# A change to a kernel

A Trainium2 kernel in raw Bass. Each change is traced through the code before it is run; then its result is given, and at the end why.

## The inputs

From the reference program:

~~~python
kernel_name = 'mk_gnn_resnorm_d4_gnn_r32_1283e8'
~~~

The reference program's inputs, by name, type and shape:

~~~text
x: float32 [50000, 128]
src: int32 [25000]
dst: int32 [25000]
edge_attr_16: float32 [25000, 16]
edge_type_8: int32 [25000]
edge_weight: float32 [25000]
edge_weight1: float32 [25000, 1]
L0_gnn_Wl0: float32 [128, 128]
L0_gnn_bl0: float32 [128]
L0_gnn_Wr0: float32 [128, 128]
L0_gnn_Wl1: float32 [128, 128]
L0_gnn_bl1: float32 [128]
L0_gnn_Wr1: float32 [128, 128]
L0_gnn_Wl2: float32 [128, 128]
L0_gnn_bl2: float32 [128]
L0_gnn_Wr2: float32 [128, 128]
L1_gnn_bond_W: float32 [16, 128]
L1_gnn_bond_b: float32 [128]
L1_gnn_eps: float32 [1]
L1_gnn_W1: float32 [128, 256]
L1_gnn_b1: float32 [256]
L1_gnn_W2: float32 [256, 128]
L1_gnn_b2: float32 [128]
L2_gnn_t: float32 [128]
L2_gnn_W1: float32 [128, 128]
L2_gnn_b1: float32 [128]
L2_gnn_g1: float32 [128]
L2_gnn_be1: float32 [128]
L2_gnn_W2: float32 [128, 128]
L2_gnn_b2: float32 [128]
L2_gnn_g2: float32 [128]
L2_gnn_be2: float32 [128]
L2_gnn_Wt: float32 [128, 128]
L2_gnn_bt: float32 [128]
L3_gnn_W1: float32 [8, 128, 128]
L3_gnn_loop_w1: float32 [128, 128]
L3_gnn_b1: float32 [128]
L3_gnn_W2: float32 [8, 128, 128]
L3_gnn_loop_w2: float32 [128, 128]
L3_gnn_b2: float32 [128]
~~~

## The kernel

This version passes the check below. Parts that the changes do not touch are left out, as marked.

~~~python
from contextlib import ExitStack
import concourse.bass as bass
from concourse import mybir
F32 = mybir.dt.float32
F16 = mybir.dt.float16
I32 = mybir.dt.int32
U16 = mybir.dt.uint16
ALU = mybir.AluOpType
ACT = mybir.ActivationFunctionType
AX = mybir.AxisListType
P = 128
N, E, D = 50000, 25000, 128
TILES = -(-E // P)
LAST = E - (TILES - 1) * P
BATCH = 7
BATCHES = TILES // BATCH
RING = 4
# ... lines 18 to 26 left out
EVERY = 3
GROUP = 2
MORE = 2
AHEAD = RING - 1
# ... lines 31 to 35 left out
TURNS = BATCHES // RING
EPS = 1e-5
assert TILES % BATCH == 0 and BATCHES % RING == 0 and TILES % 2 == 0
SAGE, GIN, GCN, RGCN = "sage", "gin", "gcn", "rgcn"
class Round:
    def __init__(self, kind, layer, source, out, res=None, relu=False, norm=False):
        self.kind, self.layer, self.source, self.out = kind, layer, source, out
        self.res, self.relu, self.norm = res, relu, norm
class Counted:
    def __init__(self, semaphore, base):
        self.semaphore, self.base = semaphore, base
class StepSemaphores:
# ... lines 48 to 52 left out
    def __init__(self, shared, totals, part, rel):
        def one(name, total, used=True):
            at = Counted(shared[name], totals[name])
# ... lines 56 to 61 left out
        self.batch_in = one("taken", 0 if rel else BATCHES + gin)
        self.hi_done = one("high", (1 + rel) * BATCHES)
        self.lo_done = one("low", (1 + rel) * BATCHES)
# ... lines 65 to 101 left out
ROUNDS = [
    Round(SAGE, 0, "x", "s1", relu=True),
    Round(SAGE, 1, "s1", "s2", relu=True),
    Round(SAGE, 2, "s2", "x1", res="x", norm=True),
    Round(GIN, 0, "x1", "x2", res="x1", norm=True),
    Round(GCN, 1, "s1", "s2", relu=True, norm=True),
    Round(GCN, 2, "s2", "x3", res="x2", relu=True, norm=True),
# ... lines 109 to 112 left out
def part_of(rd):
    return {(SAGE, 0): 0, (SAGE, 1): 1, (SAGE, 2): 2, (RGCN, 1): 1, (RGCN, 2): 2, (GIN, 0): 3, (GCN, 1): 4, (GCN, 2): 5}[rd.kind, rd.layer]
def build_gnn(nc, A, out_ap, rounds=ROUNDS):
    ctx = ExitStack()
    with ctx:
# ... lines 118 to 121 left out
        def sem(name):
            return ctx.enter_context(nc.semaphore(name))
# ... lines 124 to 128 left out
        for name in ("s1", "s2", "x1", "x2", "x3"):
            dram[name] = nc.dram_tensor(f"node_{name}", (N, D), F32, kind="Internal").ap()
        type_dram = nc.dram_tensor("type_scratch", (BATCHES, BATCH * P), F16, kind="Internal").ap()
        dinv_dram = nc.dram_tensor("dinv_scratch", (NHALF, HALF), F32, kind="Internal").ap()
        raw = sb("raw", [P, RING * BATCH, D])
        msg = sb("msg", [P, TILES, 2 * D], F16)
# ... lines 135 to 140 left out
        type_in = sb("type_in", [P, RING, BATCH * P], F16)
        ecol = sb("ecol", [P, TILES, 4], F16)
        onehot = sb("onehot", [P, 2 * EVERY + MORE * GROUP, HALF], F16)
# ... lines 144 to 164 left out
        place = sb("place", [P, NHALF * EVERY])
# ... lines 166 to 195 left out
        before, diag = (edge_v[:, k, :] for k in range(2))
# ... lines 197 to 220 left out
        p_dense = ps("p_dense", [P, 2, HALF])
# ... lines 222 to 224 left out
        type_rows = msg[0:HT, 0:2, 0:P]
        related = (p_edge[:, :], p_tr[:, :])
        embedded = (p_edge[:, :], p_tr[:, :])
        QUARTERS = ((0, 4), (4, BATCH))
# ... lines 229 to 241 left out
        pads_set = sem("pads_set")
        edges_in = sem("edges_in")
        iotas = sem("iotas")
        dve_prep = sem("dve_prep")
        prep_to_pe = sem("prep_to_pe")
        pe_prep = sem("pe_prep")
        rows_ready = sem("rows_ready")
        rows_stored = sem("rows_stored")
        dinv_turned, dinv_copied, dinv_stored = sem("dinv_turned"), sem("dinv_copied"), sem("dinv_stored")
        lists_in = sem("lists_in")
        types_ready = sem("types_ready")
        types_stored = sem("types_stored")
# ... lines 254 to 266 stand in the diff
        per_batch = [BATCH + (rd.kind in (GIN, RGCN)) for rd in rounds]
        landed_before = [TURNS * sum(per_batch[:r]) for r in range(len(rounds))]
        def round_weights(rd):
            def rep(name):
                return A[name].partition_broadcast(P)
            if rd.kind == GIN:
                out = [(w[:, q, :], A["L1_gnn_W1"][:, q * D:(q + 1) * D]) for q in range(2)]
                out += [(w[:, 2 + q, :], A["L1_gnn_W2"][q * P:(q + 1) * P, :]) for q in range(2)]
                out += [(bias[:, :], rep("L1_gnn_b2")), (b1_col[:, :], A["L1_gnn_b1"]),
                        (one_eps[:, :], rep("L1_gnn_eps"))]
                return out
            if rd.kind == GCN:
# ... lines 279 to 288 left out
        sage_weights = [(w[:, j, :], A[f"L0_gnn_{name}"]) for j, name in enumerate(
            ("Wl0", "Wr0", "Wl1", "Wr1", "Wl2", "Wr2"))]
        sage_weights += [(sage_bias[:, k:k + 1], A[f"L0_gnn_bl{k}"].rearrange("(p o) -> p o", o=1)) for k in range(3)]
        sage_weights_in = sem("sage_weights_in")
# ... lines 293 to 295 left out
        bond_in = sem("bond_in")
        shared = {name: sem(name) for name in StepSemaphores.NAMES}
        shared.update({f"{name}{a}": sem(f"{name}{a}") for name in StepSemaphores.PAIRS for a in range(2)})
        totals = dict.fromkeys(shared, 0)
        S = [StepSemaphores(shared, totals, part_of(rd), rd.kind == RGCN) for rd in rounds]
        weights_in = sem("weights_in")
        weights_of = [16 * len(round_weights(rd)) if rd.kind != SAGE else 0 for rd in rounds]
        R = [RoundSemaphores(weights_in, sum(weights_of[:r]), sem(f"oh_ready{r}"), sem(f"oh_used{r}"))
             for r in range(len(rounds))]
# ... lines 305 to 312 left out
                entries, engines=[kind], min_val=0, max_val=(1 << 31) - 1,
                skip_runtime_bounds_check_because="entries that the setup computes and clamps")[1]
        def group_of(eng, word):
            return eng.snap((word & (WORD - 1)).with_bounds(min_val=0, max_val=WORD - 1))
        def tile_in(eng, word):
            return eng.snap(((word >> 16) & 255).with_bounds(min_val=0, max_val=TILES - EVERY))
        def batch_in_word(eng, word):
            return eng.snap(((word >> 24) & 31).with_bounds(min_val=0, max_val=BATCHES))
        def tile_of(t0, i0, i, j):
            return (t0 + (i - i0) * GROUP + (EVERY + j)).with_bounds(min_val=0, max_val=TILES - 1)
        def ring_place(i, j):
# ... lines 324 to 330 stand in the diff
            if isinstance(semaphore, Counted):
                semaphore, value = semaphore.semaphore, value + semaphore.base
            eng.wait_ge(semaphore, value)
            eng.sem_inc(passed, 1)
        def tile_ap(buf, t, lo=None, hi=None):
            s = buf[:, bass.ds(t, 1), :] if lo is None else buf[:, bass.ds(t, 1), lo:hi]
            return flat(s)
        def half_of(it, a):
            return (0 if isinstance(it, int) and it == NPAIR - 1 else it * (-PAIR) + TOP) + a * HALF
        def half_rows(d, it, a):
            return d[bass.ds(half_of(it, a), HALF), :].rearrange("(p b) d -> p (b d)", b=ROWS)
# ... lines 342 to 349 left out
        def wait(eng, counted, value):
            if not isinstance(value, int) or value > 0:
                eng.wait_ge(counted.semaphore, value + counted.base)
        def run_steps(eng, step, end=NPAIR - 1, begin=2, extra=1):
            for it in range(begin):
                step(it)
            with eng.Fori(begin, end) as it:
                step(it)
            for it in range(end, NPAIR + extra):
                step(it)
        def all_stored(eng, r):
            for counted_ in S[r].stored + (S[r].scaled_stored if rounds[r].kind == GIN else []) + (
                    S[r].feature_stored if part_of(rounds[r]) == 5 else []):
                wait(eng, counted_, 16 * NPAIR)
        def pair_list(eng, kind, row):
            first, second, third = packed(words[0:1, bass.ds(row, 3)], kind)
            i1 = group_of(eng, second)
            return ((tile_in(eng, first), group_of(eng, first), i1),
                    (tile_in(eng, second), i1, group_of(eng, third), tile_in(eng, third))), (first, second, third)
        def later_list(eng, kind, row):
            items, (first, second, third) = pair_list(eng, kind, row)
            return (batch_in_word(eng, second), batch_in_word(eng, first), batch_in_word(eng, third)), items
        def odd_list(eng, kind, row):
            items, (first, second, third) = pair_list(eng, kind, row)
            return (batch_in_word(eng, second), batch_in_word(eng, first)), items
        def single_list(eng, kind, row):
            first, second = packed(words[0:1, bass.ds(row, 2)], kind)
            return tile_in(eng, first), group_of(eng, first), group_of(eng, second)
# ... lines 378 to 390 stand in the diff
            return end
        block = ctx.enter_context(nc.Block())
        @block.sync
        def _(sp):
            sp.wait_ge(pads_set, 1)
            for name, buf in edge_arrays:
                sp.dma_start(buf[:, :], A[name]).then_inc(edges_in, 16)
            flat_dst = A["dst_flat"]
            sp.dma_start(dst_rows[:, 0, :], flat_dst[0:HT * P].rearrange("(p e) -> p e", e=P)).then_inc(edges_in, 16)
            sp.dma_start(dst_rows[0:HT - 1, 1, :],
                         flat_dst[HT * P:(TILES - 1) * P].rearrange("(p e) -> p e", e=P)).then_inc(edges_in, 16)
# ... lines 402 to 410 left out
            def sage(r, rd, k):
# ... lines 412 to 456 left out
                def next_weights():
                    if r + 1 == len(rounds) or rounds[r + 1].kind == SAGE:
# ... lines 459 to 462 left out
                    for dst_ap, src_ap in round_weights(rounds[r + 1]):
# ... lines 464 to 490 left out
                def step(it):
                    if k == 2 and rd.kind == SAGE:
# ... lines 493 to 534 left out
                if k == 2 and rd.kind == SAGE:
# ... lines 536 to 544 left out
                run_steps(sp, step, NPAIR - 2, begin=4 if k >= 4 else 2, extra=4 if k == 5 else 3 if k == 4 else 1)
# ... lines 546 to 552 left out
            for r, rd in enumerate(rounds):
# ... lines 554 to 556 left out
                if rd.kind == SAGE:
                    sage(r, rd, rd.layer)
                    continue
                sage(r, rd, part_of(rd))
            all_stored(sp, len(rounds) - 1)
        @block.gpsimd
        def _(pool):
            nc.gpsimd.iota(col_i[:, :], pattern=[[1, ROWS], [ROWS, P]], base=0, channel_multiplier=0).then_inc(iotas, 1)
            nc.gpsimd.iota(lane_i[:, :], pattern=[[1, 2 * P]], base=0, channel_multiplier=0).then_inc(iotas, 1)
            nc.gpsimd.iota(odd_i[:, :], pattern=[[2, NPAIR + 1], [4, 2]], base=-1, channel_multiplier=0).then_inc(iotas, 1)
            nc.gpsimd.iota(row_i[:, :], pattern=[[0, 1]], base=0, channel_multiplier=1).then_inc(iotas, 1)
# ... lines 568 to 582 stand in the diff
                               ).then_inc(gathered[0], 16)
                all_stored(pool, r - 1)
                def attributes(e):
                    wait(pool, q.emb_done, 2 * e)
                    pool.dma_start(attr_now[0:BATCH * DE, :], A["edge_attr_16"][e:e + 1, :, :].rearrange("o f e -> f (o e)")
                                   ).then_inc(gathered[e % RING], 16)
                def gather(e):
                    if e >= RING:
                        wait(pool, q.emb_used, 2 * (e - RING + 1) + 2)
# ... lines 592 to 598 stand in the diff
                    at = min(e, BATCHES - 1) * BATCH
                    share = ew1[:, at:at + BATCH].unsqueeze(2).to_broadcast([P, BATCH, D])
                    nc.gpsimd.tensor_tensor(edge_v[:, :, :], edge_v[:, :, :], share, ALU.mult
                                            ).then_inc(q.weighed.semaphore, 1)
                gather(0)
                hand_over(0)
                gather(1)
                for e in range(BATCHES + 1):
                    weigh(e)
                    if e + 1 < BATCHES:
                        attributes(e + 1)
                    if e + 2 < BATCHES:
                        gather(e + 2)
                    if e < BATCHES:
                        hand_over(e + 1)
            def sage(r, src_d, rel, weight):
                q = S[r]
                if rel:
# ... lines 617 to 623 stand in the diff
                                              ).then_inc(q.copied.semaphore, 1)
# ... lines 625 to 643 stand in the diff
                        pool.dma_start(type_in[:, e % RING, :], type_dram[e:e + 1, :].partition_broadcast(P)
                                       ).then_inc(gathered[e % RING], 16)
                    if e > 2:
                        hand_over(e - 1)
                    elif e < 2:
                        hand_over(e)
                hand_over(BATCHES - 1)
                if rel:
                    wait(pool, q.copied, BATCHES)
                    pool.sem_inc(q.copied.semaphore, 1)
            for r, rd in enumerate(rounds):
                s = R[r]
                src_d = dram[rd.source]
                if rd.kind == GIN:
                    gin_edges(r, src_d)
# ... lines 659 to 661 left out
                sage(r, src_d, int(rd.kind == RGCN), ew if rd.kind == GCN else inv_e)
        @block.scalar
        def _(act):
            PT = mybir.EngineType.Activation
            act.wait_ge(lists_in, 16)
            act.wait_ge(sage_weights_in, 16 * len(sage_weights))
            def sage(r, k, rel):
# ... lines 669 to 673 left out
                def batch(e):
                    if k == 3:
                        wait_apart(act, q.weighed, e + 1)
                        nc.scalar.activation(msg[:, bass.ds(e * BATCH, BATCH), 0:D], edge_v[:, :, :], ACT.Copy
                                             ).then_inc(q.hi_done.semaphore, 1)
                        gelu(e + 1)
                        return
                    if not rel:
                        wait_apart(act, q.batch_in, e + 1)
                    if rel:
                        for part, (j0, j1) in enumerate(QUARTERS):
                            wait_apart(act, q.masked_used, e * (2 * REL) + (REL * (part + 2)))
                            nc.scalar.activation(
                                msg[:, bass.ds(e * BATCH + j0, j1 - j0), 0:D],
                                related[part][:, 0:(j1 - j0) * D].rearrange("p (j d) -> p j d", d=D), ACT.Copy
                                ).then_inc(q.hi_done.semaphore, 1)
                        return
                    nc.scalar.activation(msg[:, bass.ds(e * BATCH, BATCH), 0:D],
                                         raw[:, bass.ds((e % RING) * BATCH, BATCH), :], ACT.Copy).then_inc(q.hi_done.semaphore, 1)
                def batches(it):
                    if rel or k == 3:
                        if exists(it + 1):
                            each_batch(act, *batch_list(act, PT, it + 1), batch)
                        return
                    if is_zero(it):
                        each_batch(act, *batch_list(act, PT, 1), batch)
                    if exists(it + 2):
                        each_batch(act, *batch_list(act, PT, it + 2), batch)
                def turn_copy(it, a):
# ... lines 703 to 706 left out
                    nc.scalar.activation(h_t[:, a, :], p_tr[:, :], ACT.Copy).then_inc(q.turn_copied.semaphore, 1)
                def sums_out(it, a):
# ... lines 709 to 712 left out
                    nc.scalar.activation(agg_t[:, a, :], p_agg[:, a, :], ACT.Copy).then_inc(q.feature_done.semaphore, 1)
# ... lines 714 to 732 left out
                def table_out(it, a):
# ... lines 734 to 737 left out
                    nc.scalar.activation(half_buf(o, a), (p_dense if rel else p_wide)[:, a, :], ACT.Copy).then_inc(q.rows_copied.semaphore, 1)
# ... lines 739 to 773 left out
                def scale_rows(it):
# ... lines 775 to 780 left out
                    for b in range(BLOCKS):
                        last = nc.scalar.activation(o[:, b, :], res_in[:, b, :], ACT.Copy,
# ... lines 783 to 789 left out
                def rows_turned(it, a):
                    if exists(it):
                        wait(act, q.turned, it * 2 + (a + 1))
                        wait(act, q.feature_stored[a], it * 16)
                        nc.scalar.activation(turned_rows[a], p_tr[:, :], ACT.Copy).then_inc(q.turn_copied.semaphore, 1)
# ... lines 795 to 805 left out
                def step(it):
# ... lines 807 to 837 left out
                        sums_out(it, 1)
                        hidden(it, 0)
                        deviation(it - 1)
                        sums_out(it + 1, 0)
                        normalise(it - 1, (0,))
                        hidden(it, 1)
                        normalise(it - 1, (1,))
                    else:
                        feature_out(it, 1)
                        deviation(it - 1)
                        feature_out(it + 1, 0)
# ... lines 849 to 861 stand in the diff
                    sums_out(0, 0)
                elif k < 3:
                    feature_out(0, 0)
                run_steps(act, step, begin=4 if k >= 4 else 2, extra=4 if k == 5 else 3 if k == 4 else 1)
            for r, rd in enumerate(rounds):
                s = R[r]
                if rd.kind == SAGE:
                    sage(r, rd.layer, False)
                    if rd.layer == 2:
                        act.wait_ge(deg_ready, 1)
                        nc.scalar.activation(dinv[:, :], dinv[:, :], ACT.Sqrt).then_inc(deg_root, 1)
# ... lines 873 to 876 left out
        def _(pe):
            PT = mybir.EngineType.PE
# ... lines 879 to 905 left out
            for k, (sums, which) in enumerate(((earlier_p, earlier_m), (later_p, later_m))):
# ... lines 907 to 913 left out
            def sage(r, k, rel):
# ... lines 915 to 929 left out
                def embed(e):
                    wait_apart(pe, q.batch_in, e + 1)
                    for part, (j0, j1) in enumerate(QUARTERS):
                        wait_apart(pe, q.emb_used, 2 * e + (part + 1))
                        nc.tensor.matmul(embedded[part][:, 0:(j1 - j0) * D], attr_now[0:BATCH * DE + 1, :],
                                         flat(bond[0:BATCH * DE + 1, j0:j1, :]), start=True, stop=True
                                         ).then_inc(q.emb_done.semaphore, 1)
                def batch(e):
# ... lines 938 to 940 left out
                    for part in range(2):
                        wait_apart(pe, q.lo_done, e * 2 + (part - 1))
                        products(e, part)
                        turn_edges(e + 1, part)
                def turn_edges(e, part):
                    if part == 0:
                        wait_apart(pe, q.copied, e + 1)
                    j0, j1 = QUARTERS[part]
                    for j in range(j0, j1):
                        last = nc.tensor.transpose(p_wide[:, part, (j - j0) * P:(j - j0 + 1) * P],
                                                   edge_v[:, j, :], ident[:, :])
                    last.then_inc(q.et_done.semaphore, 1)
                def products(e, part):
                    j0, j1 = QUARTERS[part]
                    for m in range(REL):
                        wait(pe, q.masked_done, e * (2 * REL) + (part * REL + m + 1))
                        for j in range(j1 - j0):
                            last = nc.tensor.matmul(
                                related[part][:, j * D:(j + 1) * D], masked[m][:, j * P:(j + 1) * P],
                                w[:, m, :], start=m == 0 and j == 0, stop=True, skip_group_check=True)
                        last.then_inc(q.masked_used.semaphore, 1)
                def item(a, t, slot, first):
                    oh = tile_ap(onehot, slot)
                    if k == 2 and not rel:
                        for b in range(4):
                            nc.tensor.matmul(p_dense[:, a, 4 * b:4 * b + 4],
                                             flat(onehot[:, bass.ds(slot, 1), b * P:(b + 1) * P]), tile_ap(ecol, t),
                                             start=first and b == 0, stop=True, skip_group_check=True)
                    nc.tensor.matmul(p_agg[:, a, :], tile_ap(msg, t, 0, D), oh, start=first, stop=True,
# ... lines 970 to 991 stand in the diff
                            last = nc.tensor.matmul(p_agg[:, a, b * P:(b + 1) * P], h_in[:, 4 * a + b, :],
                                                    scaled_ident if k == 3 else two_ident,
                                                    start=False, stop=True, skip_group_check=True)
                        last.then_inc(q.out_done.semaphore, 1)
                        return
                    if k:
                        wait(pe, q.loaded[a], it * 16 + 16)
                        nc.tensor.matmul(p_agg[:, a, :], w[:, REL if rel else 3 if k == 1 else 5, :], half_buf(h_in, a), start=False,
                                         stop=True, skip_group_check=True).then_inc(q.out_done.semaphore, 1)
                        return
                    wait(pe, q.loaded[a], it * 16 + 16)
                    wait(pe, q.turn_copied, it * 2 + a)
                    for b in range(4):
                        last = nc.tensor.transpose(p_tr[:, b * P:(b + 1) * P], h_in[:, 4 * a + b, :], ident[:, :])
                    last.then_inc(q.turned.semaphore, 1)
# ... lines 1007 to 1076 left out
                def step(it):
                    if exists(it + 1):
                        if k == 3:
                            these, (now, after) = odd_list(pe, PT, it * 2 + 1)
                        elif rel:
                            (e0, e1, e2), (now, after) = later_list(pe, PT, it * 2 + 1)
                            these = e1, e2
                        else:
                            now, after = pair_list(pe, PT, it * 2 + 1)[0]
                    elif exists(it):
                        now = single_list(pe, PT, it * 2 + 1)
                    if k == 3:
                        if exists(it + 1):
                            each_batch(pe, *these, batch)
                        if exists(it):
                            first_half(it, 1, now)
                        hidden(it, 0)
                        biased_rows(it - 1, 1)
                        if exists(it + 1):
                            wait_apart(pe, q.lo_done, these[1])
                            first_half(it + 1, 0, after)
# ... lines 1098 to 1100 left out
                    if k >= 4:
                        if exists(it):
                            first_half(it, 1, now)
# ... lines 1104 to 1108 left out
                        if exists(it + 1):
                            first_half(it + 1, 0, after)
# ... lines 1111 to 1114 left out
                    if exists(it):
                        first_half(it, 1, now)
# ... lines 1117 to 1121 left out
                    if exists(it + 1):
                        if rel:
                            wait_apart(pe, q.lo_done, these[0] * 2)
                        first_half(it + 1, 0, after)
                    if k == 0:
                        second_half(it, 1)
                        rows(it, 0)
                    else:
                        rows(it, 1)
                    if rel and exists(it + 2):
                        each_batch(pe, *these, batch)
                if rel:
                    for part in range(2):
                        turn_edges(0, part)
                if k == 3:
# ... lines 1137 to 1149 stand in the diff
            for r, rd in enumerate(rounds):
                s = R[r]
                if rd.kind == SAGE:
                    sage(r, rd.layer, False)
                    continue
                pe.wait_ge(s.weights_in, weights_of[r] + s.weights_before)
                if rd.kind == GCN and rd.layer == 1:
                    pe.wait_ge(const_pe, 1)
                    nc.tensor.matmul(p_wide[:, 0, 0:D], t_rep[:, :], w[:, 1, :], start=True, stop=True
                                     ).then_inc(const_used, 1)
                sage(r, part_of(rd), rd.kind == RGCN)
        @block.vector
        def _(dve):
            PT = mybir.EngineType.DVE
# ... lines 1164 to 1203 left out
            link(V.tensor_tensor(rest, ew[:, :], part[0], ALU.subtract))
            link(V.tensor_copy(part[1], rest))
            link(V.tensor_tensor(rest, rest, part[1], ALU.subtract))
# ... lines 1207 to 1231 left out
            link(V.tensor_scalar(first, first, float(TILES - EVERY), None, ALU.min))
            link(V.tensor_scalar(last1, first, float(EVERY), None, ALU.add))
            link(V.tensor_tensor(last1, last1, far, ALU.max))
            link(V.scalar_tensor_tensor(out=some, in0=last1, scalar=float(-EVERY), in1=first,
                                        op0=ALU.add, op1=ALU.subtract))
            link(V.tensor_scalar(o[g, 1, 0:GROUPS], colf[g, 0:GROUPS], float(GROUP), some, ALU.mult, ALU.is_lt))
            link(V.tensor_reduce(n_items[g, :], o[g, 1, 0:GROUPS], AX.X, ALU.add))
            link(V.tensor_scalar(some, n_items[g, :], float(-GROUP), float(TILES - EVERY), ALU.mult, ALU.add))
            link(V.tensor_tensor(first, first, some, ALU.min))
            link(V.tensor_scalar(last1, n_items[g, :], float(GROUP), float(EVERY), ALU.mult, ALU.add))
# ... lines 1242 to 1246 left out
            link(V.tensor_scalar(seen, colf[g, g], rowf[g, 0:1], 0.0, ALU.subtract, ALU.max))
# ... lines 1248 to 1310 left out
            def sage_round(r, k, rel):
                q, rounds_s = S[r], R[r]
                def embedded_sum(e):
                    wait_apart(dve, q.batch_in, e + 1)
                    for part, (j0, j1) in enumerate(QUARTERS):
                        wait_apart(dve, q.emb_done, 2 * e + (part + 1))
                        V.tensor_tensor(
                            edge_v[:, j0:j1, :], raw[:, bass.ds((e % RING) * BATCH + j0, j1 - j0), :],
                            embedded[part][:, 0:(j1 - j0) * D].rearrange("p (j d) -> p j d", d=D), ALU.add
                            ).then_inc(q.emb_used.semaphore, 1)
                def masks(e, part):
                    j0, j1 = QUARTERS[part]
                    wait_apart(dve, q.et_done, e * 2 + (part + 3))
                    cols = slice(0, (j1 - j0) * P)
                    for m in range(REL):
                        wait(dve, q.masked_used, e * (2 * REL) + (part * REL + m + 1))
                        V.scalar_tensor_tensor(
                            out=masked[m][:, cols],
                            in0=flat(type_in[:, bass.ds(e % RING, 1), j0 * P:j1 * P]), scalar=float(m),
                            in1=p_wide[:, part, cols], op0=ALU.is_equal, op1=ALU.mult
                            ).then_inc(q.masked_done.semaphore, 1)
                def low_part(e, part):
                    j0, j1 = QUARTERS[part]
                    wait(dve, q.hi_done, e * 2 + (part + 1))
                    V.tensor_tensor(msg[:, bass.ds(e * BATCH + j0, j1 - j0), D:2 * D],
                                    related[part][:, 0:(j1 - j0) * D].rearrange("p (j d) -> p j d", d=D),
                                    msg[:, bass.ds(e * BATCH + j0, j1 - j0), 0:D], ALU.subtract
                                    ).then_inc(q.lo_done.semaphore, 1)
                def batch(e):
                    if k == 3:
                        wait_apart(dve, q.hi_done, e + 1)
                        V.tensor_tensor(msg[:, bass.ds(e * BATCH, BATCH), D:2 * D], edge_v[:, :, :],
                                        msg[:, bass.ds(e * BATCH, BATCH), 0:D], ALU.subtract
                                        ).then_inc(q.lo_done.semaphore, 1)
                        wait_apart(dve, q.lo_done, e + 1)
# ... lines 1346 to 1353 left out
                    wait(dve, q.hi_done, e + 1)
                    V.tensor_tensor(msg[:, bass.ds(e * BATCH, BATCH), D:2 * D],
                                    raw[:, bass.ds((e % RING) * BATCH, BATCH), :],
                                    msg[:, bass.ds(e * BATCH, BATCH), 0:D], ALU.subtract).then_inc(q.lo_done.semaphore, 1)
                def compare(it, a, slot, t):
                    return V.tensor_scalar(tile_ap(onehot, slot), iota[:, :], dst_f[:, bass.ds(t, 1)],
                                           negbase[:, bass.ds(it * 2 + a, 1)], ALU.subtract, ALU.is_equal)
                def fixed(it, a):
                    if not exists(it):
                        return
                    wait(dve, q.out_done, it * 2 + (a - 1))
                    for j in range(EVERY):
                        last = V.tensor_scalar(tile_ap(onehot, EVERY * a + j), iota[:, :],
                                               place[:, bass.ds((it * 2 + a) * EVERY + j, 1)], None, ALU.is_equal)
                    last.then_inc(q.every_ready.semaphore, 1)
                def first_onehots(it, a, t0):
                    for j in range(EVERY):
                        last = compare(it, a, EVERY * a + j, (t0 + j).with_bounds(min_val=0, max_val=TILES - 1))
                    last.then_inc(q.every_ready.semaphore, 1)
                    V.tensor_scalar(place[:, bass.ds((it * 2 + a) * EVERY, EVERY)],
                                    dst_f[:, bass.ds(t0.with_bounds(min_val=0, max_val=TILES - EVERY), EVERY)],
                                    negbase[:, bass.ds(it * 2 + a, 1)], None, ALU.add)
                def more_onehots(it, a, these):
                    t0, i0, i1 = these
                    with dve.If(i0 < i1):
# ... lines 1379 to 1383 left out
                def next_items(it):
                    if not exists(it + 1):
                        if exists(it):
                            more_onehots(it, 1, single_list(dve, PT, it * 2 + 1))
                        return None, None, None
                    if exists(it + 2):
                        (e0, e1, e2), (now, after) = later_list(dve, PT, it * 2 + 1)
                        if is_zero(it):
                            each_batch(dve, e0, e1, batch)
                        ahead = (e1, e2)
                    else:
                        now, after = pair_list(dve, PT, it * 2 + 1)[0]
# ... lines 1396 to 1401 left out
                def batches_ahead(these):
                    if these:
                        each_batch(dve, *these, batch)
                def list_of(it):
                    if exists(it + 1):
                        return odd_list(dve, PT, it * 2 + 1)
                    if exists(it):
                        return None, (single_list(dve, PT, it * 2 + 1),)
                    return None, ()
                def take_in(these):
                    if these[0]:
                        each_batch(dve, *these[0], batch)
# ... lines 1414 to 1440 left out
                def statistics(it, a):
                    if k < 2 or not exists(it):
                        return
                    wait_apart(dve, q.rows_copied, it * 2 + (a + 1))
                    for b in range(4 * a, 4 * a + 4):
                        last = V.bn_stats(stats[0][:, b, :], tile_ap(v_ring, (it % 2) * BLOCKS + b))
                    last.then_inc(q.bn_done.semaphore, 1)
                    if a == 1:
                        wait_apart(dve, q.bn_done, it * 2 + 2)
                        for b in range(BLOCKS):
                            last = V.bn_aggr(mv[0][:, b, :], stats[0][:, b, :])
                        last.then_inc(q.var_done.semaphore, 1)
# ... lines 1453 to 1470 left out
                def wide(row):
                    return row[:, :].unsqueeze(1).to_broadcast([P, BLOCKS, D])
# ... lines 1473 to 1507 left out
                                           scalar=-1.0, in1=rstd[1][:, :], op0=ALU.mult, op1=ALU.mult
                                           ).then_inc(q.moved2.semaphore, 1)
                def first_gcn_step(it):
                    shift(it - 2)
                    these = list_of(it + 1)
                    scaled_sums(it + 1, 0)
                    take_in(these)
                    further(it + 1, 1, these)
                    fixed(it + 2, 0)
                    further(it + 2, 0, these)
# ... lines 1518 to 1525 stand in the diff
                    these = list_of(it + 1)
                    take_in(these)
                    further(it + 1, 1, these)
                    fixed(it + 2, 0)
                    further(it + 2, 0, these)
                    scaled_sums(it + 1, 1)
                    statistics(it, 0)
                    statistics(it, 1)
                    scale_and_move(it)
                    fixed(it + 2, 1)
# ... lines 1536 to 1538 left out
                def scale_rows(it):
# ... lines 1540 to 1544 left out
                    V.tensor_tensor(u[:, :, :], o[:, :, :],
                                    dinv[:, bass.ds(it * BLOCKS, BLOCKS)].unsqueeze(2).to_broadcast([P, BLOCKS, D]),
                                    ALU.mult).then_inc(q.scaled.semaphore, 1)
                def gin_step(it):
                    add(it, 0)
                    these = list_of(it + 1)
                    statistics(it, 0)
                    take_in(these)
                    further(it + 1, 1, these)
                    fixed(it + 2, 0)
                    further(it + 2, 0, these)
                    add(it, 1)
                    statistics(it, 1)
                    scale_rows(it - 1)
                    fixed(it + 2, 1)
                    scale_and_move(it)
                def mean_step(it):
# ... lines 1562 to 1570 stand in the diff
                    further(it + 1, 1, these)
                    degrees(it + 1, 0)
                    fixed(it + 2, 0)
                    further(it + 2, 0, these)
                def second_mean_step(it):
                    fixed(it + 1, 1)
                    these = list_of(it + 1)
                    take_in(these)
                    further(it + 1, 1, these)
                    fixed(it + 2, 0)
                    further(it + 2, 0, these)
                def first_relational_step(it):
                    fixed(it + 1, 1)
                    these = list_of(it + 1)
                    fixed(it + 2, 0)
                    take_in(these)
                    further(it + 1, 1, these)
                    further(it + 2, 0, these)
# ... lines 1589 to 1596 stand in the diff
                    scale_and_move(it)
                    add(it + 1, 0)
                    statistics(it + 1, 0)
                    fixed(it + 2, 1)
                def first_list_taken(these):
                    if rel:
                        fixed(1, 0)
                    take_in(these)
                    further(0, 1, these)
                    degrees(0, 0)
                    if not rel:
                        fixed(1, 0)
                    further(1, 0, these)
                    if k >= 4:
                        scaled_sums(0, 1)
                        fixed(1, 1)
                        if k == 5:
                            scaled_sums(1, 0)
                    elif k == 3:
                        fixed(1, 1)
                    elif rel and k == 2:
                        add(0, 0)
                        statistics(0, 0)
                        fixed(1, 1)
# ... lines 1621 to 1629 left out
                if not r:
                    now, after = pair_list(dve, PT, 0)[0]
                    first_onehots(0, 0, now[0])
                    first_onehots(0, 1, after[0])
                    early_batches(dve, PT, batch)
                    more_onehots(0, 0, now)
                    run_steps(dve, step)
                    return
                wait(dve, S[r - 1].out_done, NHALF)
                fixed(0, 0)
                fixed(0, 1)
                if k == 3:
# ... lines 1642 to 1654 stand in the diff
                first_list_taken(list_of(0))
                if rel:
                    turns, begin, extra = (first_relational_step, second_relational_step)[k - 1], 1, 1
                else:
                    turns, begin, extra = {1: (second_mean_step, 1, 1), 2: (mean_step, 2, 1), 3: (gin_step, 2, 1),
                                           4: (first_gcn_step, 2, 2), 5: (second_gcn_step, 2, 2)}[k]
                run_steps(dve, turns, end=NPAIR - 2, begin=begin, extra=extra)
            def exact_parts(row, parts):
                link(V.tensor_copy(part_half[0], row[0:3, :]))
                link(V.tensor_tensor(part_rest, row[0:3, :], part_half[0], ALU.subtract))
                link(V.tensor_copy(part_half[1], part_rest))
                link(V.tensor_tensor(part_rest, part_rest, part_half[1], ALU.subtract))
# ... lines 1667 to 1693 left out
            for r, rd in enumerate(rounds):
                s = R[r]
                if rd.kind == SAGE:
# ... lines 1697 to 1712 left out
def kernel(**inputs):
# ... lines 1714 to 1729 left out
    for name, a in inputs.items():
# ... lines 1731 to 1739 left out
    for name, a in laid.items():
# ... lines 1741 to 1745 left out
~~~

## The check

Each version is built for the chip and then run in the instruction-level simulator with its race detector on. The run must end, and the outputs must be finite and agree with the reference within bounds. A version can fail by a data race, a semaphore race, a deadlock, NaN or inf, wrong values, a read of memory that it has not written, or a refusal by the build. The simulator fills memory that was never written with NaN and refuses most reads of bytes that still belong to an earlier tile.

## Change 1, to the kernel above

~~~diff
--- before.py
+++ after.py
@@ -254,13 +254,6 @@
         inv_ready = sem("inv_ready")
         passed = sem("passed")
         gathered = [sem(f"gathered{q}") for q in range(RING)]
-        first_rows, first_in, first_high, first_low = (
-            sem("first_rows"), sem("first_in"), sem("first_high"), sem("first_low"))
-        early = [r for r, rd in enumerate(rounds) if r and rd.kind in (SAGE, GCN)]
-        def split(r):
-            return sum(x <= r for x in early)
-        def rows_landed(r, e):
-            return 16 * (per_batch[r] * (e // RING + 1) + landed_before[r] - (0 if e % RING else EVERY * split(r)))
         deg_ready, deg_root = sem("deg_ready"), sem("deg_root")
         const_pe, const_used, constants = sem("const_pe"), sem("const_used"), sem("constants")
         constants_of = {3: 1, 4: 2, 5: 3}
@@ -324,7 +317,7 @@
             return ((i % MORE) * GROUP + (2 * EVERY + j)).with_bounds(
                 min_val=2 * EVERY, max_val=2 * EVERY + MORE * GROUP - 1)
         def each_batch(eng, e0, e1, body):
-            with eng.If(e1 > e0):
+            with eng.If(e0 < e1):
                 with eng.Fori(e0, e1) as e:
                     body(e.with_bounds(min_val=0, max_val=BATCHES - 1))
         def wait_apart(eng, semaphore, value):
@@ -378,13 +371,9 @@
         def batch_list(eng, kind, pair):
             end, begin = packed(words[0:1, bass.ds(pair * 2 - 1, 2)], kind)
             return batch_in_word(eng, begin), batch_in_word(eng, end)
-        def early_batches(eng, kind, body, head=None):
+        def early_batches(eng, kind, body):
             (word,) = packed(words[0:1, 2:3], kind)
             end = eng.snap(((word >> 24) & 31).with_bounds(min_val=1, max_val=BATCHES))
-            if head:
-                head()
-                each_batch(eng, 1, end, body)
-                return end
             if body:
                 with eng.Fori(0, end) as e:
                     body(e.with_bounds(min_val=0, max_val=BATCHES - 1))
@@ -568,15 +557,13 @@
             nc.gpsimd.iota(base_i[:, :], pattern=[[-PAIR, NPAIR], [HALF, 2]], base=TOP,
                            channel_multiplier=0).then_inc(iotas, 1)
             pool.wait_ge(edges_in, 16 * edge_loads)
-            def gather_batch(r, src_d, e, weigh_first=None):
+            def gather_batch(r, src_d, e):
                 for j in range(BATCH):
                     t = e * BATCH + j
-                    if weigh_first and j == BATCH - 2:
-                        weigh_first()
                     nc.gpsimd.indirect_dma_start(
                         out=raw[:, (e % RING) * BATCH + j, :], out_offset=None, in_=src_d,
                         in_offset=bass.IndirectOffsetOnAxis(ap=src_i[:, t:t + 1], axis=0),
-                    ).then_inc(first_rows if weigh_first and j < EVERY else gathered[e % RING], 16)
+                    ).then_inc(gathered[e % RING], 16)
             def gin_edges(r, src_d):
                 q = S[r]
                 pool.dma_start(attr_now[0:BATCH * DE, :], A["edge_attr_16"][0:1, :, :].rearrange("o f e -> f (o e)")
@@ -592,7 +579,7 @@
                     gather_batch(r, src_d, e)
                 def hand_over(e):
                     if e < BATCHES:
-                        pool.wait_ge(gathered[e % RING], rows_landed(r, e))
+                        pool.wait_ge(gathered[e % RING], 16 * (per_batch[r] * (e // RING + 1) + landed_before[r]))
                     pool.sem_inc(q.batch_in.semaphore, 1)
                 def weigh(e):
                     wait(pool, q.gelu_done, e + 1)
@@ -617,7 +604,7 @@
                     pool.wait_ge(types_stored, 16)
                 def hand_over(e):
                     slot = e % RING
-                    pool.wait_ge(gathered[slot], rows_landed(r, e))
+                    pool.wait_ge(gathered[slot], 16 * (per_batch[r] * (e // RING + 1) + landed_before[r]))
                     if rel:
                         wait(pool, q.et_done, 2 * e + 2)
                         nc.gpsimd.tensor_copy(edge_v[:, :, :], raw[:, slot * BATCH:(slot + 1) * BATCH, :]
@@ -625,19 +612,13 @@
                         return
                     if e == 0 and r == 0:
                         pool.wait_ge(inv_ready, 1)
-                    begin = EVERY if e == 0 and r in early else 0
-                    mine = raw[:, slot * BATCH + begin:(slot + 1) * BATCH, :]
-                    share = weight[:, e * BATCH + begin:(e + 1) * BATCH].unsqueeze(2).to_broadcast([P, BATCH - begin, D])
+                    mine = raw[:, slot * BATCH:(slot + 1) * BATCH, :]
+                    share = weight[:, e * BATCH:(e + 1) * BATCH].unsqueeze(2).to_broadcast([P, BATCH, D])
                     nc.gpsimd.tensor_tensor(mine, mine, share, ALU.mult).then_inc(q.batch_in.semaphore, 1)
-                def weigh_first():
-                    pool.wait_ge(first_rows, 16 * EVERY * split(r))
-                    nc.gpsimd.tensor_tensor(
-                        raw[:, 0:EVERY, :], raw[:, 0:EVERY, :],
-                        weight[:, 0:EVERY].unsqueeze(2).to_broadcast([P, EVERY, D]), ALU.mult).then_inc(first_in, 1)
                 for e in range(BATCHES):
                     if e >= RING:
                         wait(pool, q.copied if rel else q.lo_done, e - RING + 1)
-                    gather_batch(r, src_d, e, weigh_first if e == 0 and r in early else None)
+                    gather_batch(r, src_d, e)
                     if rel:
                         if e >= RING:
                             wait(pool, q.lo_done, 2 * (e - RING + 1))
@@ -849,13 +830,7 @@
                         normalise(it - 1)
                 if k == 3:
                     gelu(0)
-                def first_batch():
-                    act.wait_ge(first_in, split(r))
-                    nc.scalar.activation(msg[:, 0:EVERY, 0:D], raw[:, 0:EVERY, :], ACT.Copy).then_inc(first_high, 1)
-                    wait(act, q.batch_in, 1)
-                    nc.scalar.activation(msg[:, EVERY:BATCH, 0:D], raw[:, EVERY:BATCH, :], ACT.Copy
-                                         ).then_inc(q.hi_done.semaphore, 1)
-                early_batches(act, PT, batch, first_batch if r in early else None)
+                early_batches(act, PT, batch)
                 if k == 0:
                     turn_copy(0, 0)
                 elif k == 3:
@@ -970,22 +945,20 @@
                                      skip_group_check=True)
                     return nc.tensor.matmul(p_agg[:, a, :], tile_ap(msg, t, D, 2 * D), oh, start=False, stop=True,
                                             skip_group_check=True)
-                def items(it, a, these, end=None):
+                def items(it, a, these):
                     t0, i0, i1 = these[:3]
                     wait(pe, q.feature_done if k or rel else q.agg_done, it * 2 + (a - 1))
                     wait_apart(pe, q.every_ready, it * 2 + (a + 1))
                     for j in range(EVERY):
                         item(a, (t0 + j).with_bounds(min_val=0, max_val=TILES - 1), EVERY * a + j, j == 0)
                     with pe.If(i0 < i1):
-                        if end is not None:
-                            wait_apart(pe, q.lo_done, end)
                         with pe.Fori(i0, i1) as i:
                             wait_apart(pe, rounds_s.oh_ready, i + 1)
                             for j in range(GROUP):
                                 last = item(a, tile_of(t0, i0, i, j), ring_place(i, j), False)
                             last.then_inc(rounds_s.oh_used, 1)
-                def first_half(it, a, these, end=None):
-                    items(it, a, these, end)
+                def first_half(it, a, these):
+                    items(it, a, these)
                     if k >= 3:
                         wait(pe, q.loaded[a], it * 16 + 16)
                         for b in range(4):
@@ -1137,13 +1110,8 @@
                     pe.wait_ge(bond_in, 16 * len(bond_weights))
                     embed(0)
                 end = early_batches(pe, PT, batch if rel or k == 3 else None)
-                if r in early:
-                    pe.wait_ge(first_low, split(r))
-                    first_half(0, 0, single_list(pe, PT, 0), end)
-                    wait_apart(pe, q.lo_done, end)
-                else:
-                    wait_apart(pe, q.lo_done, end * (1 + rel))
-                    first_half(0, 0, single_list(pe, PT, 0))
+                wait_apart(pe, q.lo_done, end * (1 + rel))
+                first_half(0, 0, single_list(pe, PT, 0))
                 if rel:
                     each_batch(pe, *batch_list(pe, PT, 1), batch)
                 run_steps(pe, step, begin=3 if k >= 4 else 2, extra=3 if k == 5 else 2 if k == 4 else 1)
@@ -1518,8 +1486,8 @@
                     scaled_sums(it + 1, 1)
                     statistics(it, 0)
                     statistics(it, 1)
+                    fixed(it + 2, 1)
                     gain_pass(it - 1)
-                    fixed(it + 2, 1)
                     scale_and_move(it)
                 def second_gcn_step(it):
                     gain_pass(it - 1)
@@ -1562,9 +1530,9 @@
                     statistics(it - 1, 0)
                     add(it - 1, 1)
                     these = list_of(it + 1)
-                    statistics(it - 1, 1)
                     degrees(it, 1)
                     fixed(it + 1, 1)
+                    statistics(it - 1, 1)
                     scale_and_move(it - 1)
                     add(it, 0)
                     take_in(these)
@@ -1589,8 +1557,8 @@
                 def second_relational_step(it):
                     add(it, 1)
                     these = list_of(it + 1)
+                    fixed(it + 2, 0)
                     statistics(it, 1)
-                    fixed(it + 2, 0)
                     take_in(these)
                     further(it + 1, 1, these)
                     further(it + 2, 0, these)
@@ -1642,13 +1610,7 @@
                     embedded_sum(0)
                 if rel:
                     masks(0, 0)
-                def first_batch():
-                    for counted, done, j0, j1 in ((Counted(first_high, split(r) - 1), first_low, 0, EVERY),
-                                                  (q.hi_done, q.lo_done.semaphore, EVERY, BATCH)):
-                        wait(dve, counted, 1)
-                        V.tensor_tensor(msg[:, j0:j1, D:2 * D], raw[:, j0:j1, :], msg[:, j0:j1, 0:D],
-                                        ALU.subtract).then_inc(done, 1)
-                early_batches(dve, PT, batch, first_batch if r in early else None)
+                early_batches(dve, PT, batch)
                 more_onehots(0, 0, single_list(dve, PT, 0))
                 if k >= 4:
                     scaled_sums(0, 0)
~~~

### Trace

1. Hunks in order.
   - (1) Drops `first_rows`, `first_in`, `first_high`, `first_low`, `early`, `split` and `rows_landed`.
   - (2) `e1 > e0` becomes `e0 < e1` in `each_batch`.
   - (3) `early_batches` loses `head`.
   - (4) `gather_batch` sends all 7 increments to `gathered[e % RING]`.
   - (5, 6) The `hand_over` thresholds are written out.
   - (7) Pool weighs all 7 tiles of batch 0 at once, and `weigh_first` goes.
   - (8) ScalarE loses `first_batch`.
   - (9, 10) PE `items` and `first_half` lose `end`, and PE waits `lo_done` before the first half.
   - (11) `fixed(it + 2, 1)` moves before `gain_pass(it - 1)`.
   - (12) `statistics(it - 1, 1)` moves behind `degrees(it, 1)` and `fixed(it + 1, 1)`.
   - (13) `fixed(it + 2, 0)` moves before `statistics(it, 1)`.
   - (14) VectorE loses `first_batch`.

2. Gather counts. TILES = 196, BATCHES = 28, TURNS = 7. In round 0 each slot takes 7 batches of 7 gathers, 49 × 16 = 784. Round 1, e = 0: the threshold is 16 × (7 + 49) = 896, and the seven gathers of batch 0 bring slot 0 from 784 to 896. e = 4: 16 × (14 + 49) = 1008. e = 24: 16 × (49 + 49) = 1568, the full total. The old expression subtracted 3 per early round on slot 0 because three gathers counted on `first_rows`. Both sides of that go together. Each threshold is everything issued to that slot so far, because `hand_over(e)` precedes the gather of e + 4, so only a full completion meets it. This fits the Trainium skill's DMA page, by which only the full increment says that the data landed.

3. GIN and RGCN rounds have `per_batch` 8, with one extra DMA per batch on `gathered[e % RING]`. They were never in `early`, and the removed correction applied to them only through earlier early rounds. With those now counting in full, no offset remains.

4. Batch 0 on Pool. `mine = raw[:, 0:7, :]`, with `share` over columns 0..6 broadcast to [P, 7, D]. The shapes agree, and the increment of `batch_in` is one, as before. The loop runs gather(0), hand_over(0), gather(1), hand_over(1), gather(2), gather(3), hand_over(2), and so on to `hand_over(27)` after the loop. Slot 0 is rewritten at e = 4 after `lo_done` ≥ 1, which VectorE now gives after subtracting the whole 7-tile batch. The reads are closed by that wait.

5. Does ScalarE still count properly? `early_batches(act, PT, batch)` runs e = 0..end-1. `batch(e)` waits `batch_in` e + 1, writes `msg` for seven tiles and increments `hi_done` once. Formerly `first_batch` also incremented `hi_done` once for batch 0, so the total stays 28. VectorE waits `hi_done` e + 1 and increments `lo_done` once. Tiles 0..2, formerly behind `first_high` and `first_low`, now lie in the same span `e * BATCH` with e = 0. No uninitialised tile is left.

6. Could ScalarE overwrite `msg` that the previous round's PE still reads? It writes only after `batch_in` 1, which follows gathers from the new source. The Pool prologue with its store waits is partly left out, but the new write starts no earlier than the old one did: `batch_in` 1 comes after all seven gathers, `first_in` came after three.

7. PE start. `end = early_batches(pe, PT, None)`, then `wait_apart(pe, q.lo_done, end * 1)`, then `first_half(0, 0)`. `end` is at least 1, so batch 0 is always covered. The same wait now stands before the three every-tiles, and the loop tiles are behind it too. Is there a cycle? VectorE produces `lo_done` in `early_batches` before `more_onehots(0, 0)`, and its inputs come from ScalarE and Pool. `fixed(0, 0)` and `fixed(0, 1)` come before that and wait on the previous round. With end = 5 or more, the gather of batch 4 waits `lo_done` 1, supplied by batch 0. None of it needs the new PE sums.

8. `each_batch` operands. With `head` gone, the printed callers pass words from `batch_in_word`, not the integer 1. `e0 < e1` has the form already used in `pe.If(i0 < i1)`, and the meaning is the same.

9. Hunk 13, k = 2 relational. `fixed(it + 2, 0)` waits `out_done` 2it + 3, half (it + 1, 0). On PE for k = 1, 2, `out_done` is incremented inside `first_half`. PE step(it) runs `first_half(it + 1, 0)` and then `rows(it, 1)`. The displaced `statistics(it, 1)` waits `rows_copied` 2it + 2, which needs `rows(it, 1)`. So the increment that `fixed` wants always lies before the one `statistics` wants on PE's queue, and cannot depend on `statistics(it, 1)`. At it = 0: `out_done` 3 precedes `rows_copied` 2. At the tail `exists(it + 2)` is false and `fixed` returns. Its one-hots for (it + 1, 0) come from VectorE step it - 1. No cycle.

10. Hunk 12, k = 2 mean. `fixed(it + 1, 1)` waits `out_done` 2it + 2, half (it, 1), from the start of PE step(it). Is it behind `statistics(it - 1, 1)`? `items(it, 1)` waits `feature_done` 2it, which is `feature_out(it - 1, 1)`. On ScalarE that call comes before `deviation(it - 2)` in step it - 1. The call gated by the moved statistics is `deviation(it - 1)`, placed after `feature_out(it, 1)` in step it. For it = 5: `out_done` 12 needs `feature_done` 10, from ScalarE step 4; `var_done` for pair 4 gates only ScalarE step 5 onward. PE's prior `rows(4, 1)` needs earlier copies. One-hots (5, 1) were made by VectorE in step 4. The SP lines are left out, but pair it - 1's output comes from `scale_and_move(it - 1)`, which followed `fixed` in both orders.

11. Does `degrees(it, 1)` lose an order by coming before the `rows_copied` wait? Its body is left out. The PE sums of (it, 1) that it needs already wait `feature_done` 2it, so the earlier half's feature copy is ordered through PE. `fixed` writes `onehot` slots 3..5, last read for (it, 1) and covered by `out_done` 2it + 2.

12. Hunk 11, GCN layer 1. `fixed(it + 2, 1)` waits `out_done` 2it + 4, half (it + 1, 1). `scaled_sums(it + 1, 1)` is already issued earlier in the same step and consumes those sums. Its body is left out, but its input is `p_agg` of that half, so `fixed` adds no later PE progress. `gain_pass(it - 1)` is now next to `scale_and_move(it)`; the `fixed` formerly between them waited only on PE. The order of `every_ready` increments within VectorE is unchanged in all three moves.

13. Weighing. The riskiest changes are the two `fixed` moves ahead of `statistics`, where a cycle could form. Steps 9 and 10 close them through PE's order `first_half(it + 1, 0)` before `rows(it, 1)`, and ScalarE's `feature_out(it, 1)` before `deviation(it - 1)`. The riskiest new access, PE's reads of `msg` tiles 0..2, is closed by `wait_apart(pe, q.lo_done, end * (1 + rel))`. The arithmetic is unchanged. The forecast is a pass, with small doubt from unprinted bodies.

Verdict before the run: it passes the check (chance of passing: 94 in 100).

### Result

The version passed the check. It also gave the right result on a Trainium2 chip.

## Why change 1 passed

A near version failed with a data race:

~~~text
PsumBankConflict: PSUM bank conflict (core 0): PE WRITE(p_dense) and the earlier DVE READ(p_dense) both use PSUM bank 3, partitions 0-31, and nothing orders them: the earlier instruction is DVE instruction #1101 and engine PE is only synchronized with DVE instructions through #1100.
Prior Instruction I-25583 : DVE TensorReduce out=[dt.float32@deg_set+4:[[392, 128], [1, 4]]] in=[dt.float32@p_dense_set+512:[[1024, 128], [4, 4], [1, 3]]] op=AluOpType.add axis=AxisListType.X 
[cut]
~~~

From that version to this one:

~~~diff
--- before.py
+++ after.py
@@ -1531,7 +1531,7 @@
                     add(it - 1, 1)
                     these = list_of(it + 1)
+                    degrees(it, 1)
                     fixed(it + 1, 1)
                     statistics(it - 1, 1)
-                    degrees(it, 1)
                     scale_and_move(it - 1)
                     add(it, 0)
~~~

The place most exposed is `mean_step`, where the change reorders `degrees(it, 1)`, `fixed(it + 1, 1)` and `statistics(it - 1, 1)`. In round k == 2, PE's `item` writes `p_dense[:, a, ...]`, and the message shows the DVE TensorReduce reading `p_dense_set+512`, the a = 1 half, which is `degrees(it, 1)`. The printed handshake is `wait_apart(pe, q.every_ready, it * 2 + (a + 1))`: PE starts half (it + 1, 1) after `fixed(it + 1, 1)` has incremented `every_ready`. That covers the reduce only if the reduce stands before `fixed` on VectorE. Here it does, as it did before the change (`degrees(it, 1)` then `fixed(it + 1, 1)`); only `statistics` moved past both.

The near version put `degrees(it, 1)` behind `fixed` and `statistics`. PE was then synchronized only through DVE #1100, and the reduce is #1101. Likely this is it = 0: `statistics(-1, 1)` presumably emits nothing there, so #1100 would be the last instruction of `fixed(1, 1)`. The PE instruction is not named; likely it is a `p_dense` matmul of half (1, 1).

The rule, from message and code: where, as here, only an increment on a VectorE compute instruction releases another engine's next write to the same PSUM bank and quadrant, VectorE's PSUM read must carry that increment or stand before it on VectorE. The Trainium skill's PSUM page says that two engines at once in one bank and quadrant raise `PSUM_COLLISION`. The near version's chip behaviour is not run.

The trace in hindsight. The forecast was right, but the deciding order was not found. Steps 9, 10 and 12 settle the deadlock side with correct counts, and steps 2 to 7 settle batch 0. Step 11 asks whether `degrees(it, 1)` loses "an order by coming before the `rows_copied` wait"; it never names `p_dense`, nor that `fixed` releases its next writer, and it rests on a left-out body. Step 13 ranks the danger as "where a cycle could form" and misses the PSUM race. Step 7 is false in "`fixed(0, 0)` and `fixed(0, 1)` come before that and wait on the previous round": their `out_done` values are -1 and 0, which `wait` skips; the separate line `wait(dve, S[r - 1].out_done, NHALF)` waits. The passing result settles the simulator doubts over unprinted bodies in steps 11 and 12.

To carry over. When a call that signals one-hots ready is moved among VectorE calls, check that every PSUM read of the half that the signal lets PE overwrite still stands before it, as well as checking for cycles.
